# Attention softmax: reduction seed, running-maximum bookkeeping and Vector waits, plus accumulation flags in the gated layer

A Trainium2 kernel in raw Bass, reviewed for correctness before it was run.

## The reference

~~~python
import numpy as np
import jax
import jax.numpy as jnp
def _softmax(x, axis=-1):
    return jax.nn.softmax(x, axis=axis)
def _gelu(x):
    return jax.nn.gelu(x, approximate=True)
def _silu(x):
    return jax.nn.silu(x)
def _sigmoid(x):
    return jax.nn.sigmoid(x)
def _layernorm(x, axis=-1, eps=1e-05):
    m = jnp.mean(x, axis=axis, keepdims=True)
    v = jnp.var(x, axis=axis, keepdims=True)
    return (x - m) / jnp.sqrt(v + eps)
def _scatter_add(tgt, idx, src, axis=0):
    return tgt.at[idx].add(src)
def _segment_sum(src, seg, n):
    return jax.ops.segment_sum(src, seg, n)
kernel_name = 'mk_gnn_preln_d4_gnn_r8_1b7988'
def setup_inputs(seed: int=0):
    np.random.seed(seed)
    _w = jnp.asarray
    def _rec_inputs():
        import jax
        import jax.numpy as jnp
        _gk = jax.random.key(seed)
        x = -0.000202 + 1 * jax.random.normal(jax.random.fold_in(_gk, 1), (6250, 128), jnp.float32)
        _s = jax.random.randint(jax.random.fold_in(_gk, 2), (50000,), 0, 6250, jnp.int32)
        _d = jax.random.randint(jax.random.fold_in(_gk, 3), (50000,), 0, 6250, jnp.int32)
        _loop = jnp.arange(6250, dtype=jnp.int32)
        src = jnp.concatenate([_s, _d, _loop])
        dst = jnp.concatenate([_d, _s, _loop])
        _o = jnp.argsort(dst, stable=True)
        src = src[_o]
        dst = dst[_o]
        edge_attr_128 = -5.16925e-05 + 1.00005 * jax.random.normal(jax.random.fold_in(_gk, 11), (106250, 128), jnp.float32)
        return (x, src, dst, edge_attr_128)
    x, src, dst, edge_attr_128 = _rec_inputs()
    def _L0_gnn_setup():
        import jax, jax.numpy as jnp
        import numpy as np
        N = 6250
        E = 100000
        F_IN = 128
        F_OUT = 128
        NEG_SLOPE = 0.2
        key = jax.random.key(seed)
        k1, k2, k3, k4 = jax.random.split(key, 4)
        x = jax.random.normal(k1, (N, F_IN), dtype=jnp.float32)
        edge_index = jax.random.randint(k2, (2, E), 0, N, dtype=jnp.int32)
        W = jax.random.normal(k3, (F_OUT, F_IN), dtype=jnp.float32) * 0.05
        a = jax.random.normal(k4, (2 * F_OUT,), dtype=jnp.float32) * 0.05
        return {'x': x, 'edge_index': edge_index, 'W': W, 'a': a}
    _L0_gnn_all = _L0_gnn_setup()
    _L0_gnn_in = {k: v for k, v in _L0_gnn_all.items() if k in ('W', 'a')}
    del _L0_gnn_all
    def _L1_gnn_setup():
        import jax, jax.numpy as jnp
        import numpy as np
        N_NODES = 6250
        N_EDGES = 200000
        DIM = 128
        SLOPE = 0.2
        key = jax.random.key(seed)
        ks = jax.random.split(key, 9)
        indices = jax.random.randint(ks[0], (2, N_EDGES), 0, N_NODES)
        features = jax.random.normal(ks[1], (N_NODES, DIM), dtype=jnp.float32)
        W1_w = jax.random.normal(ks[2], (DIM, DIM), dtype=jnp.float32) * 0.05
        W1_b = jax.random.normal(ks[3], (DIM,), dtype=jnp.float32) * 0.05
        W2_w = jax.random.normal(ks[4], (DIM, DIM), dtype=jnp.float32) * 0.05
        W2_b = jax.random.normal(ks[5], (DIM,), dtype=jnp.float32) * 0.05
        Watt_w = jax.random.normal(ks[6], (DIM, DIM), dtype=jnp.float32) * 0.05
        Watt_b = jax.random.normal(ks[7], (DIM,), dtype=jnp.float32) * 0.05
        a = jax.random.normal(ks[8], (2 * DIM, 1), dtype=jnp.float32) * 0.05
        return {'indices': indices, 'features': features, 'num_nodes': N_NODES, 'W1_w': W1_w, 'W1_b': W1_b, 'W2_w': W2_w, 'W2_b': W2_b, 'Watt_w': Watt_w, 'Watt_b': Watt_b, 'a': a}
    _L1_gnn_all = _L1_gnn_setup()
    _L1_gnn_in = {k: v for k, v in _L1_gnn_all.items() if k in ('W1_w', 'W1_b', 'W2_w', 'W2_b', 'Watt_w', 'Watt_b', 'a')}
    del _L1_gnn_all
    def _L2_gnn_setup():
        import jax, jax.numpy as jnp
        import numpy as np
        N = 6250
        E = 200000
        D = 128
        L = 3
        key = jax.random.key(seed)
        ks = jax.random.split(key, 8)
        x = jax.random.normal(ks[0], (N, D), dtype=jnp.float32)
        edge_index = jax.random.randint(ks[1], (2, E), 0, N, dtype=jnp.int64)
        s = 1.0 / np.sqrt(D)
        W_pre = jax.random.uniform(ks[2], (D, D), jnp.float32, -s, s)
        b_pre = jnp.zeros((D,), jnp.float32)
        W_conv = jax.random.uniform(ks[3], (L, D, D), jnp.float32, -s, s)
        b_conv = jnp.zeros((L, D), jnp.float32)
        s2 = 1.0 / np.sqrt(2 * D)
        W_upd = jax.random.uniform(ks[4], (L, 2 * D, D), jnp.float32, -s2, s2)
        b_upd = jnp.zeros((L, D), jnp.float32)
        return {'x': x, 'edge_index': edge_index, 'W_pre': W_pre, 'b_pre': b_pre, 'W_conv': W_conv, 'b_conv': b_conv, 'W_upd': W_upd, 'b_upd': b_upd}
    _L2_gnn_all = _L2_gnn_setup()
    _L2_gnn_in = {k: v for k, v in _L2_gnn_all.items() if k in ('W_pre', 'b_pre', 'W_conv', 'b_conv', 'W_upd', 'b_upd')}
    del _L2_gnn_all
    def _L3_gnn_setup():
        import jax, jax.numpy as jnp
        import numpy as np
        N_NODES = 6250
        N_EDGES = 100000
        C = 128
        D = 128
        Z = 2 * C + D
        key = jax.random.key(seed)
        ks = jax.random.split(key, 7)
        x = jax.random.normal(ks[0], (N_NODES, C), dtype=jnp.float32)
        edge_index = jax.random.randint(ks[1], (2, N_EDGES), 0, N_NODES, dtype=jnp.int64)
        edge_attr = jax.random.normal(ks[2], (N_EDGES, D), dtype=jnp.float32)
        s = 1.0 / np.sqrt(Z)
        W_f = jax.random.uniform(ks[3], (Z, C), dtype=jnp.float32, minval=-s, maxval=s)
        b_f = jax.random.uniform(ks[4], (C,), dtype=jnp.float32, minval=-s, maxval=s)
        W_s = jax.random.uniform(ks[5], (Z, C), dtype=jnp.float32, minval=-s, maxval=s)
        b_s = jax.random.uniform(ks[6], (C,), dtype=jnp.float32, minval=-s, maxval=s)
        return {'x': x, 'edge_index': edge_index, 'edge_attr': edge_attr, 'W_f': W_f, 'b_f': b_f, 'W_s': W_s, 'b_s': b_s}
    _L3_gnn_all = _L3_gnn_setup()
    _L3_gnn_in = {k: v for k, v in _L3_gnn_all.items() if k in ('W_f', 'b_f', 'W_s', 'b_s')}
    del _L3_gnn_all
    return {'x': x, 'src': src, 'dst': dst, 'edge_attr_128': edge_attr_128, 'L0_gnn_W': _L0_gnn_in['W'], 'L0_gnn_a': _L0_gnn_in['a'], 'L1_gnn_W1_w': _L1_gnn_in['W1_w'], 'L1_gnn_W1_b': _L1_gnn_in['W1_b'], 'L1_gnn_W2_w': _L1_gnn_in['W2_w'], 'L1_gnn_W2_b': _L1_gnn_in['W2_b'], 'L1_gnn_Watt_w': _L1_gnn_in['Watt_w'], 'L1_gnn_Watt_b': _L1_gnn_in['Watt_b'], 'L1_gnn_a': _L1_gnn_in['a'], 'L2_gnn_W_pre': _L2_gnn_in['W_pre'], 'L2_gnn_b_pre': _L2_gnn_in['b_pre'], 'L2_gnn_W_conv': _L2_gnn_in['W_conv'], 'L2_gnn_b_conv': _L2_gnn_in['b_conv'], 'L2_gnn_W_upd': _L2_gnn_in['W_upd'], 'L2_gnn_b_upd': _L2_gnn_in['b_upd'], 'L3_gnn_W_f': _L3_gnn_in['W_f'], 'L3_gnn_b_f': _L3_gnn_in['b_f'], 'L3_gnn_W_s': _L3_gnn_in['W_s'], 'L3_gnn_b_s': _L3_gnn_in['b_s']}
def reference(x, src, dst, edge_attr_128, L0_gnn_W, L0_gnn_a, L1_gnn_W1_w, L1_gnn_W1_b, L1_gnn_W2_w, L1_gnn_W2_b, L1_gnn_Watt_w, L1_gnn_Watt_b, L1_gnn_a, L2_gnn_W_pre, L2_gnn_b_pre, L2_gnn_W_conv, L2_gnn_b_conv, L2_gnn_W_upd, L2_gnn_b_upd, L3_gnn_W_f, L3_gnn_b_f, L3_gnn_W_s, L3_gnn_b_s):
    import jax
    import jax.numpy as jnp
    def _L0_gnn_ref(x, edge_index, W, a):
        import jax, jax.numpy as jnp
        import numpy as np
        N = 6250
        E = 100000
        F_IN = 128
        F_OUT = 128
        NEG_SLOPE = 0.2
        src = edge_index[0]
        dst = edge_index[1]
        h = x @ W.T
        s_src = h @ a[:F_OUT]
        s_dst = h @ a[F_OUT:]
        e = s_src[src] + s_dst[dst]
        e = jnp.where(e > 0, e, NEG_SLOPE * e)
        row_max = jax.ops.segment_max(e, src, num_segments=N)
        row_max = jnp.maximum(row_max, 0.0)
        v = jnp.exp(e - row_max[src])
        row_sum = jax.ops.segment_sum(v, src, num_segments=N)
        row_sum = jnp.where(row_sum == 0, 1.0, row_sum)
        v = v / row_sum[src]
        out = jax.ops.segment_sum(v[:, None] * h[dst], src, num_segments=N)
        return out
    def _L1_gnn_ref(indices, features, num_nodes, W1_w, W1_b, W2_w, W2_b, Watt_w, Watt_b, a):
        import jax, jax.numpy as jnp
        import numpy as np
        N_NODES = 6250
        N_EDGES = 200000
        DIM = 128
        SLOPE = 0.2
        src, dst = (indices[0], indices[1])
        d = W1_w.shape[1]
        h_att = features @ Watt_w + Watt_b
        a1, a2 = (a[:d], a[d:])
        e = jax.nn.leaky_relu(h_att[src] @ a1 + h_att[dst] @ a2, SLOPE)
        e = e - jnp.max(e)
        exp_e = jnp.exp(e)
        denom = jax.ops.segment_sum(exp_e, dst, num_segments=num_nodes)
        alpha = exp_e / (denom[dst] + 1e-09)
        h_msg = features @ W1_w + W1_b
        weighted = h_msg[src] * alpha
        h_neigh = jax.ops.segment_sum(weighted, dst, num_segments=num_nodes)
        h_self = features
        sum_h = h_self + h_neigh
        prod_h = h_self * h_neigh
        return jax.nn.leaky_relu(sum_h + prod_h @ W2_w + W2_b, SLOPE)
    def _L2_gnn_ref(x, edge_index, W_pre, b_pre, W_conv, b_conv, W_upd, b_upd):
        import jax, jax.numpy as jnp
        import numpy as np
        N = 6250
        E = 200000
        D = 128
        L = 3
        h = x @ W_pre + b_pre
        src = edge_index[0]
        dst = edge_index[1]
        loop_mask = (src != dst).astype(h.dtype)[:, None]
        for l in range(L):
            msgs = h[src] * loop_mask
            agg = jax.ops.segment_sum(msgs, dst, num_segments=N)
            x_neigh = agg @ W_conv[l] + b_conv[l]
            h = jnp.concatenate([x_neigh, h], axis=-1) @ W_upd[l] + b_upd[l]
            h = jax.nn.relu(h)
        return h
    def _L3_gnn_ref(x, edge_index, edge_attr, W_f, b_f, W_s, b_s):
        import jax, jax.numpy as jnp
        import numpy as np
        N_NODES = 6250
        N_EDGES = 100000
        C = 128
        D = 128
        Z = 2 * C + D
        src = edge_index[0]
        dst = edge_index[1]
        z = jnp.concatenate([x[dst], x[src], edge_attr], axis=-1)
        gate = jax.nn.sigmoid(z @ W_f + b_f)
        core = jax.nn.softplus(z @ W_s + b_s)
        msg = gate * core
        agg = jax.ops.segment_sum(msg, dst, num_segments=x.shape[0])
        return x + agg
    edge_index = jnp.stack([src, dst])
    h = jnp.maximum(_layernorm(x, axis=-1), 0.0)
    x = x + _L0_gnn_ref(h, edge_index, L0_gnn_W, L0_gnn_a)
    h = jnp.maximum(_layernorm(x, axis=-1), 0.0)
    x = x + _L1_gnn_ref(edge_index, h, 6250, L1_gnn_W1_w, L1_gnn_W1_b, L1_gnn_W2_w, L1_gnn_W2_b, L1_gnn_Watt_w, L1_gnn_Watt_b, L1_gnn_a)
    h = jnp.maximum(_layernorm(x, axis=-1), 0.0)
    x = x + _L2_gnn_ref(h, edge_index, L2_gnn_W_pre, L2_gnn_b_pre, L2_gnn_W_conv, L2_gnn_b_conv, L2_gnn_W_upd, L2_gnn_b_upd)
    h = jnp.maximum(_layernorm(x, axis=-1), 0.0)
    x = x + _L3_gnn_ref(h, edge_index, edge_attr_128, L3_gnn_W_f, L3_gnn_b_f, L3_gnn_W_s, L3_gnn_b_s)
    return x
_drawn_inputs = setup_inputs
def setup_inputs(seed=0):
    import zlib
    import numpy as np
    out = dict(_drawn_inputs(seed))
    spreads = {'L2_gnn_b_pre': (0.0, 0.1), 'L2_gnn_b_conv': (0.0, 0.1), 'L2_gnn_b_upd': (0.0, 0.1)}
    factors = {'L0_gnn_a': 6.926,
     'L1_gnn_W1_b': 200.0,
     'L1_gnn_Watt_w': 200.0,
     'L1_gnn_Watt_b': 64.0,
     'L1_gnn_a': 200.0,
     'L3_gnn_b_f': 6.972,
     'L3_gnn_b_s': 4.523,
     'L1_gnn_W1_w': 50.291,
     'L1_gnn_W2_w': 43.465}
    for name, (base, spread) in spreads.items():
        noise = np.random.default_rng([zlib.crc32(name.encode()), seed]).standard_normal(out[name].shape)
        drawn = base * np.exp(spread * noise) if base else spread * noise
        out[name] = jnp.asarray(drawn.astype(out[name].dtype))
    for name, factor in factors.items():
        out[name] = (out[name] * factor).astype(out[name].dtype)
    return out
~~~

## The kernel before

This version produced NaN or inf:

~~~text
NonfiniteError: dt.float32@slab_b_set+512:[[6848, 128], [1, 128]]_acted has 15232 nonfinite elements, 92.96875%
~~~

Parts that the change does not touch are left out, as marked.

~~~python
from contextlib import ExitStack
import concourse.bass as bass
from concourse import mybir
F32 = mybir.dt.float32
BF16 = mybir.dt.bfloat16
I32 = mybir.dt.int32
ALU = mybir.AluOpType
ACT = mybir.ActivationFunctionType
AX = mybir.AxisListType
RMAX = bass.bass_isa.ReduceOp.max
P = 128
N = 6250
E = 106250
D = 128
BLKS = -(-N // P)
TAIL = N - (BLKS - 1) * P
NB = BLKS + 3
BUCKETS = BLKS + 1
COLS = 832
LASTROW = E - (P - 1) * COLS
PADS = P * COLS - E
PADKEY = BLKS * P
U = 4
RING = 4
TILES = 880
BATCHES = TILES // U
assert (E + BLKS * (P - 1)) // P + -(-PADS // P) <= TILES and BATCHES % RING == 0
REC = 4
FAR = -1.0e30
SLOPE = 0.2
SU = 8
SR = 4
SLAB = NB * 131 + 36
W_ATT = 131
DB = 2
DBATCHES = NB // DB
def steps(eng, count, ring, lag, step):
    for s in range(ring):
        step(s, s)
    with eng.Fori(1, count // ring) as i:
        for r in range(ring):
            step(i * ring + r, r)
    for s in range(count, count + lag):
        step(s, s % ring)
def past(s, lag):
    return not isinstance(s, int) or s >= lag
def within(s, count):
    return not isinstance(s, int) or s < count
def block_registers(nc, eng, words, batch):
    word = eng.value_load(words[0:1, bass.ds(batch, 1)], min_val=0, max_val=0x3F3F3F3F)
    return [nc.s_assert_within(eng.snap((word >> (8 * k)) & 63), 0, BLKS - 1,
                               skip_runtime_bounds_check_because="a tile's block is counted over BLKS - 1 blocks")
            for k in range(U)]
def hold_wait(eng, passed):
    eng.sem_inc(passed, 1)
def gnn(nc, io, out):
    with ExitStack() as ctx:
        def sb(name, shape, dt=F32):
            return ctx.enter_context(nc.sbuf_tensor(name, shape, dt))
        def dram(name, shape, dt=F32):
            return nc.dram_tensor(name, shape, dt, kind="Internal").ap()
        in_use = []
        def sem(name):
            in_use.append(nc.alloc_semaphore(name=name))
# ... lines 65 to 107 left out
        def constants():
            loaded, made, filled = sem("c_loaded"), sem("c_made"), sem("c_filled")
            with nc.Block() as block:
                @block.gpsimd
                def _(pool):
                    pool.memset(ident[:], 0.0).then_inc(made, 1)
                    pool.memset(tri[:], 1.0).then_inc(made, 1)
                    pool.iota(lane[:], pattern=[[1, P]], base=0, channel_multiplier=0,
                              allow_small_or_imprecise_dtypes=True).then_inc(made, 1)
                    pool.iota(lane_bf[:], pattern=[[1, P]], base=0, channel_multiplier=0,
                              allow_small_or_imprecise_dtypes=True).then_inc(made, 1)
                    pool.wait_ge(made, 4)
                    pool.affine_select(out=ident[:], in_=ident[:], compare_op=ALU.not_equal, fill=1.0, base=0,
# ... lines 121 to 149 left out
        def place_edges(tag, key_in, nbr_in, home, table, order, with_loops, scatter_of=None):
# ... lines 151 to 156 left out
            with ExitStack() as local, nc.Block() as block:
                tot = local.enter_context(nc.psum_tensor(f"{tag}_tot", [P, 512], F32))
                bas = local.enter_context(nc.psum_tensor(f"{tag}_bas", [P, 512], F32))
                til = local.enter_context(nc.psum_tensor(f"{tag}_til", [P, 2, 512], F32))
                @block.sync
                def _(sp):
# ... lines 163 to 168 left out
                    sp.wait_ge(ready, 2)
                    sp.dma_start(table[:, :], fill).then_inc(cleared, 16)
                    sp.wait_ge(cleared, 16)
                @block.vector
                def _(dve):
# ... lines 174 to 199 left out
                    with dve.Fori(0, BUCKETS) as b:
                        dve.tensor_scalar(v["mask"], v["blk"], lane[:, bass.ds(b, 1)], 0.0, ALU.is_equal, ALU.add,
                                          accum_out=cnt[:, bass.ds(b, 1)]).then_inc(masked, 1)
                        dve.wait_ge(masked, b + 1)
                    link(dve.tensor_copy(cnt[:, BUCKETS:BUCKETS + 1], ones[:, 0:1]))
# ... lines 205 to 216 left out
                    dve.tensor_scalar(v["mask"][0:BUCKETS, 0:TILES - COLS], v["scan"][0:BUCKETS, 0:TILES - COLS],
                                      float(COLS), start[0:BUCKETS, 1:2], ALU.add, ALU.is_ge).then_inc(counted, 1)
                    dve.wait_ge(summed, 3)
                    link(dve.tensor_copy(base[:, 0:BUCKETS], bas[:, 0:BUCKETS]))
# ... lines 221 to 237 left out
                    with dve.Fori(0, BUCKETS) as b:
# ... lines 239 to 241 left out
                        dve.tensor_tensor_scan(v["scan"], v["mask"], v["mask"], base[:, bass.ds(b, 1)],
                                               ALU.add, ALU.max).then_inc(masked, 1)
                        dve.wait_ge(masked, b * 3 + BUCKETS + 2)
                        hold_wait(dve, passed)
                        dve.copy_predicated(v["pos"], v["mask"].bitcast(I32), v["scan"]).then_inc(masked, 1)
                        dve.wait_ge(masked, b * 3 + BUCKETS + 3)
# ... lines 248 to 252 left out
                def _(pe):
# ... lines 254 to 257 left out
                    pe.matmul(tot[0:BUCKETS, 1:2], tri[0:BUCKETS, 0:BUCKETS], start[0:BUCKETS, 0:1],
                              start=True, stop=True).then_inc(summed, 1)
                    pe.wait_ge(counted, 3)
                    pe.matmul(bas[:, 0:BUCKETS], tri[:, :], cnt[:, 0:BUCKETS], start=True, stop=False)
# ... lines 262 to 266 left out
                    pe.matmul(til[:, 1, COLS - 512:TILES - 512], pk, v["mask"][0:BUCKETS, 0:TILES - COLS],
                              start=True, stop=True).then_inc(summed, 1)
                @block.gpsimd
                def _(pool):
# ... lines 271 to 283 left out
                    pool.iota(v["scan"], pattern=[[1, COLS]], base=0, channel_multiplier=0,
                              allow_small_or_imprecise_dtypes=True).then_inc(placed, 1)
                    if scatter_of:
                        scatter(pool, *scatter_of)
        scatter_rec = sb("scatter_rec", [P, SR, SU * REC])
        scatter_slot = sb("scatter_slot", [P, SR, SU], I32)
        def scatter(pool, tag, home, table):
# ... lines 291 to 295 left out
            def step(s, r):
# ... lines 297 to 299 left out
                pool.tensor_copy(scatter_rec[:, r, :], record[:, bass.ds(s * (SU * REC), SU * REC)])
                pool.tensor_copy(scatter_slot[:, r, :], v["slot"][:, bass.ds(s * SU, SU)]).then_inc(staged, 1)
                pool.wait_ge(staged, s + 1)
                hold_wait(pool, passed)
                for k in range(SU):
                    pool.indirect_dma_start(
# ... lines 306 to 308 left out
            for r in range(SR):
                pool.wait_ge(sent[r], 16 * SU * (COLS // SU // SR))
        def load_sorted(tag, table, order, extra=None, with_loops=False):
            got, split = sem(f"{tag}_got"), sem(f"{tag}_split")
            raw = slab_b[:, 0:TILES * REC]
# ... lines 314 to 328 left out
        def load_weights():
# ... lines 330 to 337 left out
            with ExitStack() as local, nc.Block() as block:
                ps = [local.enter_context(nc.psum_tensor(f"w_ps{i}", [P, 512], F32)) for i in range(5)]
# ... lines 340 to 413 left out
        def dense(tag, sources, mats, bias, width, target=None, target2=None, table=None, relu=False):
# ... lines 415 to 424 left out
            with ExitStack() as local, nc.Block() as block:
                tp = [local.enter_context(nc.psum_tensor(f"{tag}_tp{r}", [P, 4, P], F32)) for r in range(2)]
                op = [local.enter_context(nc.psum_tensor(f"{tag}_op{r}", [P, DB, 256], F32)) for r in range(2)]
                @block.scalar
                def _(act):
                    def step(s, r):
                        if within(s, DBATCHES):
                            if past(s, 2):
                                act.wait_ge(turned, s - 1)
                            for i, src in enumerate(sources):
                                last = act.activation(stage[r][:, i, :, :], src[:, bass.ds(s * DB, DB), :], ACT.Copy)
                            last.then_inc(staged, 1)
                        if past(s, 1):
# ... lines 438 to 466 left out
                def _(dve):
                    def step(q, r):
                        dve.wait_ge(produced, q + 1)
                        if target is None and past(q, 2):
                            dve.wait_ge(stored[r], (q - r) * 8)
                        halves = ([(oring[r], 0, width)] if target is None else
                                  [(target[:, bass.ds(q * DB, DB), :], 0, width)] if target2 is None else
                                  [(t[:, bass.ds(q * DB, DB), :], i * D, D) for i, t in enumerate((target, target2))])
                        for dst, at, w in halves:
                            if bias is None:
                                last = dve.tensor_copy(dst, op[r][:, :, at:at + w])
                            else:
                                last = dve.tensor_tensor(dst, op[r][:, :, at:at + w],
                                                         bias[:, at:at + w].unsqueeze(1).to_broadcast([P, DB, w]),
                                                         ALU.add)
                        if relu:
                            last.then_inc(added, 1)
                            dve.wait_ge(added, q + 1)
                            last = dve.tensor_scalar(halves[0][0], halves[0][0], 0.0, None, ALU.max)
                        last.then_inc(evacuated, 1)
                    steps(dve, DBATCHES, 2, 0, step)
                if table is not None:
                    trows = table.rearrange("(b p) f -> p b f", p=P)
                    @block.sync
                    def _(sp):
                        def step(q, r):
                            sp.wait_ge(evacuated, q + 1)
                            src = oring[r] if target is None else target[:, bass.ds(q * DB, DB), :]
                            sp.dma_start(trows[:, bass.ds(q * DB, DB), :], src).then_inc(stored[r], 16)
                        steps(sp, DBATCHES, 2, 0, step)
                        for r in range(2):
                            sp.wait_ge(stored[r], 16 * (DBATCHES // 2))
        def gathers(pool, tag, sources, freed):
            staged, passed = sem(f"{tag}_staged"), sem(f"{tag}_passed")
            got = [sem(f"{tag}_got{r}") for r in range(RING)]
            def step(s, r):
                if past(s, RING):
                    pool.wait_ge(freed, s - (RING - 1))
                for table, idx, stage, ring in sources:
                    last = pool.tensor_copy(stage[:, r, :], idx[:, bass.ds(s * U, U)])
                last.then_inc(staged, 1)
                pool.wait_ge(staged, s + 1)
                hold_wait(pool, passed)
                for k in range(U):
                    for table, idx, stage, ring in sources:
                        pool.indirect_dma_start(
                            out=ring[:, r, k, :], out_offset=None, in_=table,
                            in_offset=bass.IndirectOffsetOnAxis(ap=stage[:, r, k:k + 1], axis=0)).then_inc(got[r], 16)
            return got, lambda: steps(pool, BATCHES, RING, 0, step)
        def arrived(eng, got, s, r, per):
            eng.wait_ge(got[r], (s // RING + 1) * per if isinstance(s, int) else (s - r) * (per // RING) + per)
        def attention(tag, table, order, own, sums, floor_at_zero, maxima=None):
            mask_ready, scored, leaky = sem(f"{tag}_mask"), sem(f"{tag}_scored"), sem(f"{tag}_leaky")
            positive = sem(f"{tag}_positive")
            shift, chain, probs = sem(f"{tag}_shift"), sem(f"{tag}_chain"), sem(f"{tag}_probs")
            turned, copied, mixed = sem(f"{tag}_turned"), sem(f"{tag}_copied"), sem(f"{tag}_mixed")
            merged, kept, cleared = sem(f"{tag}_merged"), sem(f"{tag}_kept"), sem(f"{tag}_cleared")
            ring = rows[:, 0:RING * U * W_ATT].rearrange("p (r k f) -> p r k f", r=RING, k=U)
            at = [0]
            def work(n):
                at[0] += n
                return slab_b[:, at[0] - n:at[0]]
            tiles4 = lambda a: a.rearrange("p (k e) -> p k e", k=U)
            mask = [tiles4(work(U * P // 2).bitcast(BF16)) for _ in range(2)]
            score = [tiles4(work(U * P)) for _ in range(2)]
            prob = [tiles4(work(U * P)) for _ in range(2)]
            prob_t = [tiles4(work(U * P)) for _ in range(2)]
            top = [work(U) for _ in range(2)]
            run = [work(U + 1) for _ in range(2)]
            drop = [work(U) for _ in range(2)]
            minus = [work(U) for _ in range(2)]
            decay = [work(U) for _ in range(2)]
            op0 = ALU.mult if floor_at_zero else ALU.add
            K = 4
            with ExitStack() as local, nc.Block() as block:
                xp = [local.enter_context(nc.psum_tensor(f"{tag}_x{r}", [P, U, P], F32)) for r in range(2)]
                tp = local.enter_context(nc.psum_tensor(f"{tag}_t", [P, U, P], F32))
                op = [local.enter_context(nc.psum_tensor(f"{tag}_o{r}", [P, U, 256], F32)) for r in range(2)]
                got = [None]
                @block.gpsimd
                def _(pool):
                    got[0], run_gathers = gathers(pool, tag, [(table, order["idx"], stage_idx, ring)], mixed)
                    run_gathers()
                @block.vector
                def _(dve):
                    dve.memset(sums, 0.0)
                    if maxima is not None:
                        dve.memset(maxima, FAR)
                    dve.memset(run[1], 0.0).then_inc(cleared, 1)
                    dve.wait_ge(cleared, 1)
                    def step(s, r):
                        r = r % 2
                        if within(s, BATCHES):
                            if past(s, 2):
                                dve.wait_ge(scored, s - 1)
                            for k in range(U):
                                last = dve.tensor_scalar(mask[r][:, k, :], lane_bf[:],
                                                         order["lo"][:, bass.ds(s * U + k, 1)], FAR,
                                                         ALU.not_equal, ALU.mult)
                            last.then_inc(mask_ready, 1)
                        if past(s, 1) and within(s, BATCHES + 1):
                            q, c = s - 1, 1 - r
                            same = order["same"][:, bass.ds(q * U, U)]
                            def link(ins, n):
                                ins.then_inc(chain, 1)
                                dve.wait_ge(chain, q * K + n)
                            dve.wait_ge(positive, q + 1)
                            if past(s, 3):
                                dve.wait_ge(merged, (q - 1) * U)
                                if maxima is not None:
                                    dve.wait_ge(kept, q - 1)
                            for k in range(U):
                                last = dve.tensor_tensor_reduce(
                                    out=score[c][:, k, :], in0=xp[c][:, k, :], in1=score[c][:, k, :], scale=1.0,
                                    scalar=FAR, op0=ALU.add, op1=ALU.max, accum_out=top[c][:, k:k + 1])
                            last.then_inc(leaky, 1)
                            dve.wait_ge(leaky, q + 1)
                            link(dve.tensor_copy(run[c][:, 0:1], run[r][:, U:U + 1]), 1)
                            link(dve.tensor_tensor_scan(run[c][:, 1:U + 1], same, top[c], run[c][:, 0:1],
                                                        op0, ALU.max), 2)
                            link(dve.tensor_tensor(drop[c], run[c][:, 0:U], same, op0), 3)
                            link(dve.tensor_tensor(drop[c], drop[c], run[c][:, 1:U + 1], ALU.subtract), 4)
                            dve.tensor_scalar(minus[c], run[c][:, 1:U + 1], -(1.0 - SLOPE), None, ALU.mult
                                              ).then_inc(shift, 1)
                        if past(s, 2):
                            q = s - 2
                            block_of = block_registers(nc, dve, order["words"], q)
                            dve.wait_ge(mixed, q + 1)
                            if maxima is not None:
                                for k in range(U):
                                    last = dve.tensor_copy(maxima[:, bass.ds(block_of[k], 1)], run[r][:, k + 1:k + 2])
                                last.then_inc(kept, 1)
                            for k in range(U):
                                acc = sums[:, bass.ds(block_of[k], 1), :].rearrange("p b f -> p (b f)")
                                dve.scalar_tensor_tensor(acc, acc, decay[r][:, k:k + 1], op[r][:, k, 0:D + 1],
                                                         ALU.mult, ALU.add).then_inc(merged, 1)
                                dve.wait_ge(merged, q * U + k + 1)
                    steps(dve, BATCHES, RING, 2, step)
                @block.tensor
                def _(pe):
                    def step(s, r4):
                        r = r4 % 2
                        if within(s, BATCHES):
                            block_of = block_registers(nc, pe, order["words"], s)
                            pe.wait_ge(mask_ready, s + 1)
                            arrived(pe, got[0], s, r4, 16 * U)
                            if past(s, 2):
                                pe.wait_ge(leaky, s - 1)
                            for k in range(U):
                                pe.matmul(xp[r][:, k, :], mask[r][:, k, :], quarter_bf[:], start=True, stop=False)
                                pe.matmul(xp[r][:, k, :], ring[:, r4, k, D + 1:D + 2].to_broadcast([P, P]),
                                          quarter[:], start=False, stop=False)
                                last = pe.matmul(xp[r][:, k, :], quarter[:],
                                                 own[:, bass.ds(block_of[k], 1)].to_broadcast([P, P]),
                                                 start=False, stop=True)
                            last.then_inc(scored, 1)
                        if past(s, 1):
                            q, c = s - 1, 1 - r
                            pe.wait_ge(probs, q + 1)
                            if past(s, 2):
                                pe.wait_ge(copied, q)
                            for k in range(U):
                                last = pe.transpose(tp[:, k, :], prob[c][:, k, :], ident[:])
                            last.then_inc(turned, 1)
                            pe.wait_ge(copied, q + 1)
                            if past(s, 3):
                                pe.wait_ge(merged, (q - 1) * U)
                            for k in range(U):
                                last = pe.matmul(op[c][:, k, 0:D + 1], prob_t[c][:, k, :],
                                                 ring[:, (r4 - 1) % RING, k, 0:D + 1], start=True, stop=True)
                            last.then_inc(mixed, 1)
                    steps(pe, BATCHES, RING, 1, step)
                @block.scalar
                def _(act):
                    def step(s, r):
                        r = r % 2
                        if within(s, BATCHES):
                            act.wait_ge(scored, s + 1)
                            if past(s, 2):
                                act.wait_ge(probs, s - 1)
                            act.activation(score[r], xp[r][:], ACT.Relu, scale=4.0).then_inc(positive, 1)
                        if past(s, 1):
                            q, c = s - 1, 1 - r
                            act.wait_ge(shift, q + 1)
                            if past(s, 3):
                                act.wait_ge(turned, q - 1)
                                act.wait_ge(merged, (q - 1) * U)
                            act.activation(decay[c], drop[c], ACT.Exp, scale=1.0 - SLOPE)
                            for k in range(U):
# ... lines 656 to 663 left out
        def spread(tag, table, sums):
            hot_ready, mixed, merged, cleared = (sem(f"{tag}_{n}") for n in ("hot", "mixed", "merged", "cleared"))
            ring = rows[:, 0:RING * U * D].rearrange("p (r k f) -> p r k f", r=RING, k=U)
            hot = [rows2[:, r * U * P:(r + 1) * U * P].rearrange("p (k e) -> p k e", k=U) for r in range(2)]
            with ExitStack() as local, nc.Block() as block:
                op = [local.enter_context(nc.psum_tensor(f"{tag}_o{r}", [P, U, D], F32)) for r in range(2)]
# ... lines 670 to 675 left out
                def _(dve):
                    dve.memset(sums, 0.0).then_inc(cleared, 1)
                    dve.wait_ge(cleared, 1)
                    def step(s, r):
                        r = r % 2
                        if within(s, BATCHES):
                            if past(s, 2):
                                dve.wait_ge(mixed, s - 1)
                            for k in range(U):
                                last = dve.tensor_scalar(hot[r][:, k, :], lane[:],
                                                         by_dst["noloop"][:, bass.ds(s * U + k, 1)], None,
                                                         ALU.is_equal)
                            last.then_inc(hot_ready, 1)
                        if past(s, 1):
                            q, c = s - 1, 1 - r
                            block_of = block_registers(nc, dve, by_dst["words"], q)
                            dve.wait_ge(mixed, q + 1)
                            for k in range(U):
                                acc = sums[:, bass.ds(block_of[k], 1), :].rearrange("p b f -> p (b f)")
                                dve.tensor_tensor(acc, acc, op[c][:, k, :], ALU.add).then_inc(merged, 1)
                                dve.wait_ge(merged, q * U + k + 1)
                    steps(dve, BATCHES, RING, 1, step)
                @block.tensor
                def _(pe):
                    def step(s, r4):
# ... lines 701 to 703 left out
                        if past(s, 2):
                            pe.wait_ge(merged, (s - 1) * U)
                        for k in range(U):
                            last = pe.matmul(op[r][:, k, :], hot[r][:, k, :], ring[:, r4, k, :], start=True, stop=True)
                        last.then_inc(mixed, 1)
                    steps(pe, BATCHES, RING, 0, step)
        def gated(tag, table, edge_rows, own_gate, own_core, sums):
            hot_ready, turned, copied, joined = (sem(f"{tag}_{n}") for n in ("hot", "turned", "copied", "joined"))
            logged, split, gate_ready, sent = (sem(f"{tag}_{n}") for n in ("logged", "split", "gate", "sent"))
            mixed, merged, cleared, chain = (sem(f"{tag}_{n}") for n in ("mixed", "merged", "cleared", "chain"))
            ring = rows[:, :].rearrange("p (r k f) -> p r k f", r=RING, k=U)
            ering = rows2[:, :].rearrange("p (r k f) -> p r k f", r=RING, k=U)
# ... lines 716 to 728 left out
            with ExitStack() as local, nc.Block() as block:
                tp = [local.enter_context(nc.psum_tensor(f"{tag}_t{r}", [P, U, P], F32)) for r in range(2)]
                zp = [local.enter_context(nc.psum_tensor(f"{tag}_z{r}", [P, U, 2 * D], F32)) for r in range(2)]
                op = [local.enter_context(nc.psum_tensor(f"{tag}_o{r}", [P, U, D], F32)) for r in range(2)]
# ... lines 733 to 740 left out
                def _(dve):
                    dve.memset(sums, 0.0).then_inc(cleared, 1)
                    dve.wait_ge(cleared, 1)
                    def step(s, r4):
                        r = r4 % 2
                        if within(s, BATCHES):
                            if past(s, 4):
                                dve.wait_ge(mixed, s - 3)
                            for k in range(U):
                                last = dve.tensor_scalar(hot[r4][:, k, :], lane[:],
                                                         by_dst["lo"][:, bass.ds(s * U + k, 1)], None, ALU.is_equal)
                            last.then_inc(hot_ready, 1)
                        if past(s, 1) and within(s, BATCHES + 1):
# ... lines 754 to 757 left out
                            dve.scalar_tensor_tensor(core[c], zp[c][:, :, D:2 * D], 0.0, soft[c][:, :, D:2 * D],
                                                     ALU.max, ALU.add).then_inc(split, 1)
                        if past(s, 2) and within(s, BATCHES + 2):
                            q = s - 2
# ... lines 762 to 764 left out
                        if past(s, 3):
                            q, c = s - 3, 1 - r
                            block_of = block_registers(nc, dve, by_dst["words"], q)
                            dve.wait_ge(mixed, q + 1)
                            for k in range(U):
                                acc = sums[:, bass.ds(block_of[k], 1), :].rearrange("p b f -> p (b f)")
                                dve.tensor_tensor(acc, acc, op[c][:, k, :], ALU.add).then_inc(merged, 1)
                                dve.wait_ge(merged, q * U + k + 1)
                    steps(dve, BATCHES, RING, 3, step)
                @block.tensor
                def _(pe):
                    def step(s, r4):
                        r = r4 % 2
                        if within(s, BATCHES):
                            pe.wait_ge(hot_ready, s + 1)
                            arrived(pe, got[0], s, r4, 2 * 16 * U)
                            if past(s, 1):
                                pe.wait_ge(copied, s)
                            for k in range(U):
                                pe.transpose(tp[0][:, k, :], hot[r4][:, k, :], ident[:])
                                last = pe.transpose(tp[1][:, k, :], ering[:, r4, k, :], ident[:])
                            last.then_inc(turned, 1)
                        if past(s, 2):
                            q = s - 2
                            pe.wait_ge(sent, q + 1)
                            if past(s, 4):
                                pe.wait_ge(merged, (q - 1) * U)
                            for k in range(U):
                                last = pe.matmul(op[r][:, k, :], hot[(r4 + 2) % 4][:, k, :], core[r][:, k, :],
                                                 start=True, stop=True)
                            last.then_inc(mixed, 1)
                        if within(s, BATCHES):
                            block_of = block_registers(nc, pe, by_dst["words"], s)
                            pe.wait_ge(copied, s + 1)
                            if past(s, 2):
                                pe.wait_ge(split, s - 1)
                            for k in range(U):
                                z = zp[r][:, k, :]
                                pe.matmul(z, edge_t[:, k, :], weights["edge"][:, :], start=True, stop=False)
                                pe.matmul(z, ident[:], ring[:, r4, k, :], start=False, stop=False)
                                for half, own in ((0, own_gate), (D, own_core)):
                                    last = pe.matmul(
                                        zp[r][:, k, half:half + D], hot_t[:, k, :],
                                        own[:, bass.ds(block_of[k], 1), :].rearrange("p b f -> p (b f)"),
                                        start=False, stop=True)
                            last.then_inc(joined, 1)
                    steps(pe, BATCHES, RING, 2, step)
                @block.scalar
                def _(act):
                    def step(s, r4):
                        r = r4 % 2
                        if within(s, BATCHES):
                            act.wait_ge(turned, s + 1)
                            if past(s, 1):
                                act.wait_ge(joined, s)
                            act.activation(hot_t, tp[0][:], ACT.Copy)
                            act.activation(edge_t, tp[1][:], ACT.Copy).then_inc(copied, 1)
                        if past(s, 2) and within(s, BATCHES + 2):
                            q = s - 2
                            act.wait_ge(split, q + 1)
                            act.activation(gate[r], gate[r], ACT.Exp).then_inc(gate_ready, 1)
                        if past(s, 1) and within(s, BATCHES + 1):
                            q, c = s - 1, 1 - r
                            act.wait_ge(joined, q + 1)
                            if past(s, 3):
                                act.wait_ge(mixed, q - 1)
                            act.activation(soft[c], zp[c][:], ACT.Abs).then_inc(chain, 1)
                            act.wait_ge(chain, q * 2 + 1)
                            act.activation(soft[c], soft[c], ACT.Exp, scale=-1.0).then_inc(chain, 1)
                            act.wait_ge(chain, q * 2 + 2)
                            act.activation(soft[c], soft[c], ACT.Ln, bias=1.0).then_inc(logged, 1)
                    steps(act, BATCHES, RING, 2, step)
        def by_node(tag, program, pool_program=None, act_program=None):
            chain = sem(f"{tag}_chain")
            with nc.Block() as block:
                @block.vector
# ... lines 841 to 854 left out
        own = sb("own", [P, BLKS])
        maxima = sb("maxima", [P, BLKS])
        node = sb("node", [P, 4, BLKS])
        spread_out = lambda a: a.unsqueeze(2).to_broadcast([P, BLKS, D])
        def own_scores(tag, table_sb):
            by_node(tag, lambda dve, link: link(dve.tensor_copy(own[:], table_sb[:, 0:BLKS, D + 2])))
        constants()
        place_edges("ps", io["src"], io["dst"], slab_acc, sorted_src, by_src, False)
        place_edges("pd", io["dst"], io["src"], slab_a, sorted_dst, by_dst, True,
                    scatter_of=("ss", slab_acc, sorted_src))
        load_sorted("ls", sorted_src, by_src, extra=lambda block: block.gpsimd(
            lambda pool: scatter(pool, "sd", slab_a, sorted_dst)))
        load_sorted("ld", sorted_dst, by_dst, with_loops=True)
        load_weights()
        release()
# ... lines 870 to 872 left out
        own_scores("o0", att)
        attention("a0", tab0, by_src, own, sums1, True)
        def finish0(dve, link):
            link(dve.tensor_scalar(node[:, 0, :], weight, 0.0, None, ALU.is_equal))
            link(dve.tensor_tensor(node[:, 1, :], weight, node[:, 0, :], ALU.add))
            link(dve.reciprocal(node[:, 2, :], node[:, 1, :]))
            link(dve.tensor_tensor(message, message, spread_out(node[:, 2, :]), ALU.mult))
            link(dve.tensor_tensor(live(x_v), live(x_v), message, ALU.add))
        by_node("f0", finish0)
        release()
        norm("n1")
        dense("d1", [h_v], [weights["l1"]], biases["l1"], W_ATT, target=att, table=tab1)
        own_scores("o1", att)
        attention("a1", tab1, by_dst, own, sums1, False, maxima=maxima[:, :])
        topped, overall, scaled = sem("topped"), sem("overall"), sem("scaled")
        prod = blocks(slab_a)
        def finish1(dve, link):
            dve.tensor_reduce(node[:, 0, 0:1], maxima[:], AX.X, ALU.max).then_inc(topped, 1)
            dve.wait_ge(overall, 1)
            link(dve.tensor_scalar(node[:, 1, :], maxima[:], node[:, 0, 1:2], None, ALU.subtract))
            dve.wait_ge(scaled, 1)
            link(dve.tensor_tensor(node[:, 3, :], weight, node[:, 2, :], ALU.mult))
            link(dve.tensor_scalar(node[:, 3, :], node[:, 3, :], 1e-9, None, ALU.add))
            link(dve.reciprocal(node[:, 3, :], node[:, 3, :]))
            link(dve.tensor_tensor(node[:, 3, :], node[:, 3, :], node[:, 2, :], ALU.mult))
# ... lines 898 to 946 left out
        with nc.Block() as block:
            @block.vector
            def _(dve):
                dve.tensor_tensor(x_v, x_v, sums2, ALU.add).then_inc(summed3, 1)
            @block.sync
            def _(sp):
# ... lines 953 to 974 left out
def kernel(**inputs):
# ... lines 976 to 979 left out
    for name, a in lay_out(inputs).items():
        arrays[f"in_{name}"] = a
        io[name] = nc.dram_tensor(f"in_{name}", a.shape, mybir.dt.from_np(a.dtype), kind="ExternalInput").ap()
    out = nc.dram_tensor("out", (N, D), F32, kind="ExternalOutput").ap()
# ... lines 984 to 987 left out
~~~

## The change

The previous version produced non-finite values in the exponentials of the attention pass, for nodes with no edge in a tile. The seed of the per-tile maximum is raised to a new constant `FLOOR`, well above the masked score, so that masked entries exponentiate to zero. The per-block maximum is now stored next to the accumulation of the same tile, under the existing `merged` semaphore, and the `kept` semaphore goes away. The reduce gets a `hold_wait` before it, and the gated layer marks only its final matmul of each tile as the end of the accumulation group.

~~~diff
--- before.py
+++ after.py
@@ -26,8 +26,9 @@
 BATCHES = TILES // U
 assert (E + BLKS * (P - 1)) // P + -(-PADS // P) <= TILES and BATCHES % RING == 0
 REC = 4
 FAR = -1.0e30
+FLOOR = -1.0e28
 SLOPE = 0.2
 SU = 8
 SR = 4
 SLAB = NB * 131 + 36
@@ -516,12 +517,12 @@
         def arrived(eng, got, s, r, per):
             eng.wait_ge(got[r], (s // RING + 1) * per if isinstance(s, int) else (s - r) * (per // RING) + per)
         def attention(tag, table, order, own, sums, floor_at_zero, maxima=None):
             mask_ready, scored, leaky = sem(f"{tag}_mask"), sem(f"{tag}_scored"), sem(f"{tag}_leaky")
-            positive = sem(f"{tag}_positive")
+            positive, passed = sem(f"{tag}_positive"), sem(f"{tag}_dve_passed")
             shift, chain, probs = sem(f"{tag}_shift"), sem(f"{tag}_chain"), sem(f"{tag}_probs")
             turned, copied, mixed = sem(f"{tag}_turned"), sem(f"{tag}_copied"), sem(f"{tag}_mixed")
-            merged, kept, cleared = sem(f"{tag}_merged"), sem(f"{tag}_kept"), sem(f"{tag}_cleared")
+            merged, cleared = sem(f"{tag}_merged"), sem(f"{tag}_cleared")
             ring = rows[:, 0:RING * U * W_ATT].rearrange("p (r k f) -> p r k f", r=RING, k=U)
             at = [0]
             def work(n):
                 at[0] += n
@@ -572,14 +573,13 @@
                                 dve.wait_ge(chain, q * K + n)
                             dve.wait_ge(positive, q + 1)
                             if past(s, 3):
                                 dve.wait_ge(merged, (q - 1) * U)
-                                if maxima is not None:
-                                    dve.wait_ge(kept, q - 1)
+                            hold_wait(dve, passed)
                             for k in range(U):
                                 last = dve.tensor_tensor_reduce(
                                     out=score[c][:, k, :], in0=xp[c][:, k, :], in1=score[c][:, k, :], scale=1.0,
-                                    scalar=FAR, op0=ALU.add, op1=ALU.max, accum_out=top[c][:, k:k + 1])
+                                    scalar=FLOOR, op0=ALU.add, op1=ALU.max, accum_out=top[c][:, k:k + 1])
                             last.then_inc(leaky, 1)
                             dve.wait_ge(leaky, q + 1)
                             link(dve.tensor_copy(run[c][:, 0:1], run[r][:, U:U + 1]), 1)
                             link(dve.tensor_tensor_scan(run[c][:, 1:U + 1], same, top[c], run[c][:, 0:1],
@@ -591,13 +591,11 @@
                         if past(s, 2):
                             q = s - 2
                             block_of = block_registers(nc, dve, order["words"], q)
                             dve.wait_ge(mixed, q + 1)
-                            if maxima is not None:
-                                for k in range(U):
-                                    last = dve.tensor_copy(maxima[:, bass.ds(block_of[k], 1)], run[r][:, k + 1:k + 2])
-                                last.then_inc(kept, 1)
-                            for k in range(U):
+                            for k in range(U):
+                                if maxima is not None:
+                                    dve.tensor_copy(maxima[:, bass.ds(block_of[k], 1)], run[r][:, k + 1:k + 2])
                                 acc = sums[:, bass.ds(block_of[k], 1), :].rearrange("p b f -> p (b f)")
                                 dve.scalar_tensor_tensor(acc, acc, decay[r][:, k:k + 1], op[r][:, k, 0:D + 1],
                                                          ALU.mult, ALU.add).then_inc(merged, 1)
                                 dve.wait_ge(merged, q * U + k + 1)
@@ -805,9 +803,9 @@
                                 for half, own in ((0, own_gate), (D, own_core)):
                                     last = pe.matmul(
                                         zp[r][:, k, half:half + D], hot_t[:, k, :],
                                         own[:, bass.ds(block_of[k], 1), :].rearrange("p b f -> p (b f)"),
-                                        start=False, stop=True)
+                                        start=False, stop=(half > 0))
                             last.then_inc(joined, 1)
                     steps(pe, BATCHES, RING, 2, step)
                 @block.scalar
                 def _(act):
~~~

## The check

The check is the build for the chip, then a run in the instruction-level simulator with its race detector on. The run must end, and the outputs must be finite and agree with the reference within bounds. The ways it can end:

A. it passes
B. a data race: two accesses to the same memory (SBUF, PSUM or DRAM) that nothing orders, a PSUM bank conflict among them
C. a semaphore race: a wait that different increments can meet, or an increment or clear that is not ordered with a wait and can change what the wait sees
D. deadlock or hang: instructions wait on each other for ever, whether the build finds the cycle, the simulator stops, or the run times out
E. NaN or inf turns up in an output or on the way
F. wrong values: finite, but they differ from the reference by more than the check allows
G. a read of memory that was never written or still holds another tile's data, or an access out of bounds
H. the build refuses the kernel: no space, an operand or instruction that the hardware rules do not allow, or a check of the builder such as low-precision accumulation
I. the chip stops the program with an error

## The review, before the run

**Numerics of the fix (main risk).** The mask is `FAR` and is multiplied by a quarter, so a masked `xp` is -2.5e29. Relu gives 0, so a masked score is also -2.5e29.

Before the change, in the second attention (`op0` is add), a node with no edge in the first tile got `run` = max(0 + FAR, -2.5e29) = -2.5e29. The exponent was then 0.8·score minus a separately rounded 0.8·run. The Trainium skill's page "ScalarE: Activation LUTs" says the affine is one fused multiply-add with a single rounding. The rounding residue of a 2e29 product is around 1e21 to 1e22, so a positive residue overflows exp.

The report fits this. `slab_b`+512 is `score[0][:, 0, :]` after two masks of 256 words. 15232 is 119·128, which leaves about 9 nodes with edges among 128 edges at a degree near 17.

With `scalar=FLOOR`, `top` is at least -1e28. A masked exponent is about -2e29 + 8e27, so it gives 0.
- Empty to empty: `drop` is 0, decay is 1, and the sum stays 0.
- Empty to real: decay is 0 and the sum was 0.
- Block change: `drop` is about -1e30, so decay is 0.
- First attention: the zero floor already dominates -1e28, so nothing changes.

**Tail lanes.** Lanes 106 to 127 of block 48 end with maximum -1e28 and weight 0. In `finish1` the rescale is exp(-8e27) = 0. The reciprocal of 1e-9 is 1e9, and times 0 it is 0, so all is finite.

**`maxima` writes.** Two tiles of one batch can share a block. The old code issued four copies back to back. Now each copy is followed by the `scalar_tensor_tensor` that increments `merged`, and by `dve.wait_ge(merged, q * U + k + 1)`. The next copy to the same column is therefore ordered. The initial memset is covered by `cleared`.

**`run` reuse without `kept`.** Batch q lives in `run[q % 2]`. It is read for `maxima` at step q+2 and overwritten at step q+3. The per-tile `merged` waits of step q+2 lie between, on the same in-order engine. The scan result was already waited for through `chain`.

**`decay` and `op`.** Scalar engine to `probs`, Tensor engine to `mixed`, then Vector waits `mixed, q + 1`. This is unchanged.

**Counts.** `merged` still rises by U per batch, 880 in all. `passed` is only incremented, never waited on, and the same `hold_wait` pattern already runs in `place_edges`. The semaphore name differs from the one in `gathers`, and one semaphore replaces another, so the total is equal. Epilogue steps 220 and 221 handle batches 218 and 219 correctly.

**PSUM.** Attention uses 2+1+4 = 7 banks. The gated layer uses 2+4+2 = 8. Ping-pong keeps Tensor writes and Vector/Scalar reads in different banks.

**`stop=(half > 0)`.** The page "PSUM — Partial Sum Buffer" says the last-matmul flag has no observable effect and that a start clears bits over the whole 2 KiB bank. In `zp`, tiles k = 0 and 1 share a bank, but tile 0 has issued all its matmuls before tile 1 starts, so no partial sum is lost. If groups are tracked per bank, the old first-half stop closed the group too early and the new form is consistent. Only per-element tracking would object.

**Gated ordering.** Tensor transposes of batch s precede its wait on `sent` of s-2. Scalar reaches `gate_ready` for s-2 after that transpose. Vector sets `hot` before anything else in its step. No cycle found. `hot` has four slots freed by `mixed, s - 3`.

**Accuracy.** In the second layer, scores spread over roughly 1e4, so very few edges survive the global maximum and the 1e-9. Float32 rounding of the scores has little to act on.

**Least trust.** Everything after the second attention (`finish1`, three `spread` layers, two-source `dense`, `gated`) was not reached by the last run, and parts of it are not shown. A fault there would most likely appear as wrong values or an unordered access.

Chances: A 54%, B 11%, C 3%, D 4%, E 6%, F 12%, G 4%, H 5%, I 1%.

Forecast: A

## The result

The version passed the check.

## Why

**The exponent of an empty row.** The earlier run stopped on a tensor at `slab_b_set+512`. The work area hands out two masks of 256 words each, so offset 512 is `score[0][:, 0, :]`. Its 15232 nonfinite elements are 119·128, which fits 119 whole rows out of 128. With 106250 edges over 6250 nodes the mean degree is 17, so one sorted tile of 128 edges reaches about eight nodes, close to the nine rows that stayed finite. The rows that failed look like the nodes without an edge so far.

In such a row every entry is masked. Taking `quarter_bf` as 0.25 on the diagonal, each score is `FAR`/4 = -2.5e29 and Relu adds nothing. With the old seed `scalar=FAR`, the row maximum was that same -2.5e29. Take `same` to hold `FAR` at a new block, and the Exp, whose lines are left out, to scale by 0.8 with `minus` as its bias. The exponent was then the difference of two products near 2e29, where one unit in the last place is about 1.9e22. Any positive remainder sends Exp to infinity. Every entry of these rows holds the same number, so all of them fail together.

With `scalar=FLOOR` the maximum of an empty row is -1e28, and a masked exponent is about -2e29 + 8e27, which gives 0. The carried values stay exact or saturate:
- Empty to empty has `drop` = 0, and the sum stays 0.
- Empty to real, or a new block, has a hugely negative `drop`, so `decay` is 0.

The slip to fear was a floor at or below -2.5e29. The masked score would win the maximum again and the infinity would return. A floor above some real scores would replace true maxima.

The first attention is not exposed in this way: `op0` is mult there, so the running maximum starts at 0 and stays at or above it.

**Running maximum per block.** Two tiles of a batch may belong to one block and write the same column of `maxima`. Each copy is now followed by an accumulation that increments `merged`, and then by `dve.wait_ge(merged, q * U + k + 1)`. The next copy is issued only after that wait. The buffer `run[r]` of batch q is rewritten in step q+3, behind those waits and behind `dve.wait_ge(merged, (q - 1) * U)`. With that wait's q equal to q+2, it asks for (q+1)·U, which is every merge of batch q. Putting the copies back in a loop of their own, with or without `kept` on the last one, would leave copies to one column with no wait between them.

**Counts.** `merged` still rises by four per batch, to 880. The Tensor engine's wait before it reuses `op[c]` asks for the merges of batches 0 to q-2, which is what the double buffer needs.

**Accumulation flags.** In `zp` one start covers all 256 columns of a tile, and both halves then add to it. Tiles 0 and 1 share a bank, but tile 0's matmuls are all issued before tile 1's start clears the bank's bits. Interleaving these two tiles would lose partial sums.

**What is not settled.** The seed, the `hold_wait`, the moved copies and `stop=(half > 0)` arrived in one version. No run has one of them left out, so only the seed is tied to the reported failure, and that by arithmetic. Whether the old `maxima` copies or the old `stop=True` would have failed is not run. The purpose of `hold_wait` is not shown, and neither is the simulator's rounding inside the activation.

## On a chip

The Trainium skill's page "ScalarE: Activation LUTs" gives exp a 400 ULP generation budget and measures errors up to 165 for inputs in [1,2). Per the page "PSUM — Partial Sum Buffer", the last-matmul flag has no observable effect on trn2, so the changed `stop` should not matter there. Nothing shown covers timing or a run on a chip.

## The review in hindsight

The forecast was right, and the numeric step decided it. The review placed `slab_b`+512 at `score[0][:, 0, :]`, factored 15232 as 119·128, matched the remaining nine rows to the node degree, and then showed that `FLOOR` moves masked exponents to about -2e29 + 8e27. That tied the change to the reported failure and did not rest on the new constant looking reasonable.

It also closed the removal of `kept` properly, by finding the `merged` waits of step q+2 between the last read of `run` and its overwrite in step q+3.

Three statements go further than the code shows. Ping-pong does not cover `tp` in either layer: the Tensor engine's waits on `copied` guard its reuse. The spread of "roughly 1e4" for second-layer scores is given without a calculation. The tail-lane value exp(-8e27) assumes a 0.8 scale in a part of the kernel that is left out; any positive scale of ordinary size would also give 0, so the conclusion stands. The single-rounding argument comes from a measurement on the chip, while the failing run was in the simulator, whose rounding is not shown.

## What to carry to other kernels

When a softmax masks with a huge negative constant, keep the seed of the running maximum well above the masked score and well below any real one. With a seed at or below the masked score, and the scaled maximum rounded separately from the scaled score, a fully masked row subtracts two huge, nearly equal numbers, and the rounding remainder reaches the exponential. When a nonfinite count is reported, divide it by the row length and place the offset in the buffer layout, since whole rows point to a per-row quantity. When a semaphore is removed, find the remaining wait that separates the last read of its buffer from the next write.
